# A change to a kernel

A Trainium2 kernel in raw Bass. Each change is traced through the code before it is run; then its result is given, and at the end why.

## The inputs

The reference program's inputs, by name, type and shape:

~~~text
x: float32 [4, 128, 64, 64]
L0_conv_g_w: float32 [64, 128]
L0_conv_g_b: float32 [64]
L0_conv_theta_w: float32 [64, 128]
L0_conv_theta_b: float32 [64]
L0_conv_phi_w: float32 [64, 128]
L0_conv_phi_b: float32 [64]
L0_conv_W_w: float32 [128, 64]
L0_conv_W_b: float32 [128]
L1_conv_Wq: float32 [128, 128]
L1_conv_bq: float32 [128]
L1_conv_Wk: float32 [128, 128]
L1_conv_bk: float32 [128]
L1_conv_Wv: float32 [128, 128]
L1_conv_bv: float32 [128]
~~~

## The kernel

This version passes the check below. Parts that the changes do not touch are left out, as marked.

~~~python
from contextlib import ExitStack
import concourse.bass as bass
from concourse import mybir
ALU = mybir.AluOpType
ACT = mybir.ActivationFunctionType
AX = mybir.AxisListType
F32 = mybir.dt.float32
F32R = mybir.dt.float32r
P = 128
QB = 512
KT = 128
TPG = 2
GC = TPG * QB
SUB = QB // P
P_BUFS = 8
LAG = 3
BATCH = 2
# ... lines 18 to 32 stand in the diff
ROW_AT = 15
# ... lines 34 to 57 stand in the diff
    B, C, N = x.shape
    IC = P // 2
    assert C == P and 2 * IC == P and N % (2 * QB) == 0
    BLOCKS = N // QB
# ... lines 62 to 75 stand in the diff
        def sem(name):
            return ctx.enter_context(nc.semaphore(name))
        mid = nc.dram_tensor("mid", [B, C, N], F32, kind="Internal").ap()
        scores = ctx.enter_context(nc.psum_tensor("scores", [P, 2, GC], F32))
# ... lines 80 to 91 stand in the diff
        p_lo = sb("p_lo", [P, 2, GC], F32R)
        mid_new = sb("mid_new", [P, 2, QB])
        x_kv = sb("x_kv", [P, QB])
# ... lines 95 to 99 left out
        whole = sb("whole", [P, QB])
# ... lines 101 to 111 left out
        part, at = {}, 0
# ... lines 113 to 115 left out
        wt_theta, wt_phi, wt_g, wt_out = part["wt_theta"], part["wt_phi"], part["wt_g"], part["wt_out"]
        wt_q, wk, wt_v, idt = part["wt_q"], part["wk"], part["wt_v"], part["idt"]
# ... lines 118 to 121 left out
        TH_B, PHI_B, OUT_B, Q_B, K_B, V_B, K_S = (vec[:, i:i + 1] for i in range(7))
# ... lines 123 to 126 left out
        s_ones = sem("s_ones")
        s_small = sem("s_small")
        s_vec = sem("s_vec")
        s_x0 = [sem(f"s_x0_{k}") for k in range(X_PARTS)]
# ... lines 131 to 136 stand in the diff
        h_k, l_k = sem("h_k"), sem("l_k")
        s_k_hi = sem("s_k_hi")
        p_v, h_v, l_v = sem("p_v"), sem("h_v"), sem("l_v")
# ... lines 140 to 142 left out
        s_reduced = sem("s_reduced")
# ... lines 144 to 147 left out
        s_shifted = sem("s_shifted")
        s_scores = sem("s_scores")
        s_whole = sem("s_whole")
# ... lines 151 to 161 left out
        s_done = sem("s_done")
        s_mid = sem("s_mid")
        s_stored = sem("s_stored")
        def cols(t, i, n=QB):
            return t[:, bass.ds(i * n, n)] if not isinstance(i, int) else t[:, i * n:(i + 1) * n]
        def image(t, b):
            return t[b] if isinstance(b, int) else t[bass.ds(b, 1)].rearrange("a c n -> (a c) n")
        def settle(eng):
# ... lines 170 to 195 stand in the diff
            return g * GROUPS + s + 3
        def probs_free(eng, g, s):
            eng.wait_ge(s_used, g * GROUPS + s + 1)
            eng.wait_ge(s_plus, added(g, s - P_BUFS) if s >= P_BUFS else g * ADDS + s + 1)
        def shifted(nth, s):
            return nth * GROUPS + s + 1
# ... lines 202 to 206 left out
        def add(eng, layer, g, parity, s):
# ... lines 208 to 210 left out
            if s == 1:
                eng.tensor_tensor(sums[:, parity], probs[:, 0], probs[:, 1], ALU.add).then_inc(s_plus, 1)
                return
            eng.wait_ge(s_plus, added(g, s - 1))
            eng.tensor_tensor(sums[:, parity], sums[:, parity], probs[:, s % P_BUFS],
                              ALU.add).then_inc(s_plus, 1)
# ... lines 217 to 226 stand in the diff
        block = ctx.enter_context(nc.Block())
        @block.sync
        def _(sp):
            sp.dma_start(const_sb[:], consts).then_inc(s_const, 16)
            for k in range(X_PARTS):
                sp.dma_start(probs[:, k], cols(x[0], k, GC)).then_inc(s_x0[k], 16)
                if k == 0:
                    sp.dma_start(x_q[:], cols(image(x, 0), 0)).then_inc(s_xq, 16)
            def load_q(g, layer, b, i):
                sp.wait_ge(p_q, g)
                if layer == 1:
                    sp.wait_ge(s_mid, (b * BLOCKS + i) * 16 + 48)
                settle(sp)
                sp.dma_start(x_q[:], cols(image((x, mid)[layer], b), i)).then_inc(s_xq, 16)
            def load_residual(g, layer, b, i):
                sp.wait_ge(s_done, g + 2)
                settle(sp)
                sp.dma_start(x_res[:], cols(image((x, mid)[layer], b), i)).then_inc(s_xres, 16)
            def store_mid(b, i, parity):
                settle(sp)
                sp.dma_start(cols(image(mid, b), i), mid_new[:, parity]).then_inc(s_mid, 16)
# ... lines 248 to 277 stand in the diff
            sp.wait_ge(s_mid, 16 * B * BLOCKS + 32)
        @block.tensor
        def _(pe):
            mm = nc.tensor.matmul
            def project(place, w, src, done):
                mm(place, w, src, start=True, stop=True).then_inc(done, 1)
            def project_keys(place, w, src, done):
                width = w.shape[1]
                for k in range(TPC):
                    last = mm(place[:, k * width:(k + 1) * width], src[:, k * KT:(k + 1) * KT], w,
                              start=True, stop=True)
                last.then_inc(done, 1)
# ... lines 290 to 329 stand in the diff
                    lo = v_lo[:, s // TPG, h * KT:(h + 1) * KT]
                    at = slice(h * QB, (h + 1) * QB)
                    mm(acc_out[:, parity], hi, p_hi[:, n, at], start=False, stop=False)
# ... lines 333 to 339 stand in the diff
                for s in range(first, first + BATCH):
# ... lines 341 to 353 stand in the diff
                pe.wait_ge(s_whole, whole_of(g, s))
                for h in range(TPG):
                    tile = s * TPG + h
                    p = probs[:, s % P_BUFS, h * QB:(h + 1) * QB]
                    last = mm(acc_out[:, parity], cols(v_vals, tile, KT), p,
# ... lines 359 to 373 stand in the diff
                for t in range(SUB):
                    last = mm(acc_out[:, parity, 2 * t:2 * t + 2], total[:, t * P:(t + 1) * P], ones[:, 0:2],
                              start=True, stop=True)
                last.then_inc(s_den, 1)
# ... lines 378 to 381 left out
            def out_projection(g, parity):
                pe.wait_ge(s_norm, g + 1)
                mm(acc_out[:, parity], wt_out, o_sb[:], start=True, stop=True).then_inc(s_wy, 1)
# ... lines 385 to 390 left out
            def first_pieces(c):
                if c == 0:
                    pe.wait_ge(h_q, 1)
                pe.wait_ge(l_phi, c + 2)
# ... lines 395 to 401 stand in the diff
                    pe.wait_ge(h_g, c - 1)
# ... lines 403 to 408 left out
            first_pieces(BLOCKS - 1)
# ... lines 410 to 420 stand in the diff
                    t, c = pieces[m]
                    if m == 0:
# ... lines 423 to 460 stand in the diff
                            denominators(g, parity)
# ... lines 462 to 464 left out
                    if s == RDEN_AT and st.prev is not None:
# ... lines 466 to 507 stand in the diff
                if bias is None:
                    return nc.scalar.activation(dst, src, ACT.Copy)
                return nc.scalar.activation(dst, src, ACT.Identity, bias=bias, scale=scale)
            def scaled(dst, src, scale):
                return nc.scalar.activation(dst, src, ACT.Copy, scale=scale)
            def take_q_whole(g, layer, src):
                act.wait_ge(p_q, g + 1)
                if not (isinstance(g, int) and g == 0):
                    act.wait_ge(l_q, g)
# ... lines 517 to 533 stand in the diff
                copy(v_hi[:, bass.ds(c, 1)] if not isinstance(c, int) else v_hi[:, c:c + 1],
                     src[:, TPG * KT:].unsqueeze(1))
                copy(cols(v_vals, c), src).then_inc(h_v, 1)
            def shift_to_row(layer, g, parity):
                act.wait_ge(s_row, g + 1)
                if layer == 0:
                    act.wait_ge(l_q, g + 1)
                    copy(qry_b[0:IC, parity], acc_out[0:IC, parity]).then_inc(s_row_sb, 1)
                else:
                    copy(shift_rows[:, parity], acc_out[:, parity]).then_inc(s_row_sb, 1)
# ... lines 544 to 560 left out
            def probs_direct(g, s):
                act.wait_ge(s_scores, g * GROUPS + s + 1)
                probs_free(act, g, s)
                nc.scalar.activation(probs[:, s % P_BUFS], scores[:, s % 2], ACT.Exp,
                                     scale=SCALES[0]).then_inc(s_whole, 1)
            act.wait_ge(s_const, 16)
            act.wait_ge(s_vec, 2)
            take_q_whole(0, 0, rough[:, 0:QB])
            take_q_hi(0, 0, rough[:, 0:QB])
# ... lines 570 to 592 stand in the diff
                        act.wait_ge(s_scores, (st.g + 1) * GROUPS)
                        take_q_hi(st.next_q[0], st.parity, two_banks(1))
                    if st.layer == 1:
# ... lines 596 to 631 stand in the diff
                t, c = piece
                dve.wait_ge(s_rough, n + 1)
                nc.vector.reduce_max(piece_max[:, t, c:c + 1], src, AX.X).then_inc(s_reduced, 1)
            def shift(g, parity):
                dve.wait_ge(s_reduced, (g + 1) * PIECES + 1)
# ... lines 637 to 689 left out
            nc.vector.tensor_copy(K_S, rough[:, 0:1]).then_inc(s_vec, 1)
            nc.vector.tensor_tensor(OUT_B, rough[:, QB:QB + 1], vec[:, 7:8], ALU.add).then_inc(s_vec, 1)
            dve.wait_ge(s_vec, 2)
            for m, piece in enumerate(pieces):
# ... lines 694 to 700 stand in the diff
                        layer, g, nth, parity = before(st)
                        if s == DEN_AT + 1:
                            reciprocals(g, parity)
                        if s == RDEN_AT + 1:
# ... lines 705 to 711 stand in the diff
                    if st.nxt is not None:
                        for _ in range(min(at[s], 2)):
# ... lines 714 to 718 left out
                if st.ends:
                    add(dve, st.layer, st.g, st.parity, GROUPS - 2)
                    add(dve, st.layer, st.g, st.parity, GROUPS - 1)
                    fold(dve, st.g, st.parity)
# ... lines 723 to 734 stand in the diff
                nc.gpsimd.tensor_tensor(dst, w, rd(hi), ALU.subtract).then_inc(done, 1)
            def split_q(g, parity, first=False):
                pool.wait_ge(h_q, g + 1)
# ... lines 738 to 750 stand in the diff
                lo_part(v_lo[:, at], cols(v_vals, 2 * c + 1, TPG * KT).unsqueeze(1), v_hi[:, at], l_v)
            def split_probs(g, nth, s):
# ... lines 753 to 764 stand in the diff
                        add(pool, st.layer, st.g, st.parity, s)
                    if s == FOLD_AT and st.prev is not None:
# ... lines 767 to 783 stand in the diff
    import concourse.bacc as bacc
# ... lines 785 to 817 left out
~~~

## The check

Each version is built for the chip and then run in the instruction-level simulator with its race detector on. The run must end, and the outputs must be finite and agree with the reference within bounds. A version can fail by a data race, a semaphore race, a deadlock, NaN or inf, wrong values, a read of memory that it has not written, or a refusal by the build. The simulator fills memory that was never written with NaN and refuses most reads of bytes that still belong to an earlier tile. The race detector takes semaphore waits and drains, with what follows from them, as order. Queue order serves between TensorE's matmuls and transposes, except in the row-tile case below; on another engine it does not order a compute instruction's write after an earlier compute instruction's read, whatever the distance. It also counts as data races, when nothing orders them, two engines on one PSUM bank and 32-partition quadrant, reads included; two matmuls from different row tiles of one tiling mode into one bank and quadrant; and two Pool instructions in which different Q7 cores both read or both write the same 16 partitions, the cores being counted from each operand's start partition. A wait on an engine's compute instruction covers its earlier compute instructions. Most reads of SBUF or PSUM bytes last written under another tensor's name are refused, padding included.

## Change 1, to the kernel above

~~~diff
--- before.py
+++ after.py
@@ -18,15 +18,17 @@
 BATCH_AT = 1
 PIECES_AT = [[3 if s in three else 2 if s < 14 else 0 for s in range(16)]
              for three in ((7, 8, 11, 13), (7, 8, 10, 12))]
-TURN_PIECES_AT = [2] * 14 + [0, 0]
 TAKE_AT = 3
 FOLD_AT = 1
 DEN_AT = 5
 RDEN_AT = 8
 OUT_AT = 10
 FINISH_AT = (11, 9)
-PHI_AT, G_AT = 9, 11
+PHI_AT, G_AT = (11, 9), (13, 11)
+OPEN_PHI_AT, OPEN_G_AT = 2, 4
 K_AT, V_AT = 11, 11
+LATE_V_AT = 10
+LATE_V_FIRST = 5
 NEXT_Q_AT = 14
 Q_LO_AT = 5
 DIAG_AT = 14
@@ -34,24 +36,37 @@
 K_LO_AT = 12
 V_LO_AT = 14
 HALVED = (1, 3, 5, 9, 11, 13)
+class Stage:
+    def __init__(self, t, layer, b, keys, prev=None, prev_nth=None, prev_b=None, prepares=None, made=None,
+                 made_keys=None, prepared_before=None, nxt=None, opening=False, late_values=False):
+        self.t, self.layer, self.b, self.keys = t, layer, b, keys
+        self.prev, self.prev_nth, self.prev_b = prev, prev_nth, prev_b
+        self.prepares, self.made, self.made_keys = prepares, made, made_keys
+        self.prepared_before, self.nxt = prepared_before, nxt
+        self.opening, self.late_values = opening, late_values
 class Step:
-    def __init__(self, layer, b, i, i_known, prev, nxt, more, blocks, pieces_per_block):
-        self.layer, self.b, self.i, self.prev, self.nxt = layer, b, i, prev, nxt
+    def __init__(self, stage, i, i_known, blocks, pieces_per_block):
+        self.stage, self.layer, self.b, self.i, self.i_known = stage, stage.layer, stage.b, i, i_known
         self.parity = i_known % 2
-        self.g = b * (2 * blocks) + layer * blocks + i
-        self.nth = b * blocks + i
-        self.turn = nxt == 1 and layer == 0
-        self.ends = self.turn or nxt is None
+        self.g = stage.t * blocks + i
+        self.nth = self.b * blocks + i
+        self.opens = i_known == 0
+        self.prev = stage.prev if self.opens else self.layer
+        self.prev_nth = stage.prev_nth if self.opens else self.nth - 1
+        self.prev_b = stage.prev_b if self.opens else self.b
+        self.prev_i = blocks - 1 if self.opens else i - 1
+        last = i_known == blocks - 1
+        self.nxt = self.layer if not last else stage.nxt[0] if stage.nxt else None
+        self.nxt_b = self.b if not last else stage.nxt[1] if stage.nxt else None
+        self.nxt_keys = stage.keys if not last else stage.nxt[2] if stage.nxt else None
+        self.new_keys = last
+        self.ends = self.nxt is None
         self.pieces = (self.g + 1) * pieces_per_block
         self.next_q = None
         if i_known < blocks - 2:
-            self.next_q = (layer, b, i + 2)
-        elif more and layer == 1:
-            self.next_q = (0, b + 1, i_known + 2 - blocks)
-        elif i_known == blocks - 2 and layer == 0:
-            self.next_q = (1, b, 0)
-        self.kv = layer == 0 and i_known > 0
-        self.phi_g = layer == 1 and more
+            self.next_q = (self.layer, self.b, i + 2)
+        elif stage.nxt:
+            self.next_q = (stage.nxt[0], stage.nxt[1], i_known + 2 - blocks)
 CONST_PARTS = (("wt_theta", P), ("wt_phi", P), ("wt_g", P // 2), ("wt_out", P), ("wt_q", P), ("wk", P),
                ("wt_v", P), ("idt", P), ("vec", 8), ("g_bias", 2))
 def build(nc, x, consts, out):
@@ -62,14 +77,13 @@
     TILES = N // KT
     GROUPS = TILES // TPG
     PIECES = SUB * BLOCKS
-    assert all(GROUPS == len(a) and sum(a) == PIECES for a in PIECES_AT) and PIECES == sum(TURN_PIECES_AT) + SUB
+    assert all(GROUPS == len(a) and sum(a) == PIECES for a in PIECES_AT)
     assert BLOCKS == 8 and LAG == 3
     ADDS = GROUPS - 1
     TPC = QB // KT
     SCALES = (1.0, float(C) ** -0.5)
     X_PARTS = 4
     pieces = [(t, c) for c in range(BLOCKS) for t in range(SUB)]
-    last_pieces = pieces[-SUB:]
     with ExitStack() as ctx:
         def sb(name, shape, dt=F32):
             return ctx.enter_context(nc.sbuf_tensor(name, shape, dt))
@@ -80,12 +94,11 @@
         rough = ctx.enter_context(nc.psum_tensor("rough", [P, GC], F32))
         acc_out = ctx.enter_context(nc.psum_tensor("acc_out", [P, 2, QB], F32))
         query_max = rough[:, 0:SUB]
-        phi_a = sb("phi_a", [P, N], F32R)
-        phi_b = sb("phi_b", [P, N], F32R)
-        k_hi = sb("k_hi", [P, N], F32R)
-        k_lo = sb("k_lo", [P, N], F32R)
+        keys_a = [sb(f"keys_a{n}", [P, N], F32R) for n in range(2)]
+        keys_b = [sb(f"keys_b{n}", [P, N], F32R) for n in range(2)]
         g_vals = sb("g_vals", [P, N // 2])
         v_vals = sb("v_vals", [P, N])
+        g_first = v_vals[:, 0:N // 2]
         v_hi = sb("v_hi", [P, BLOCKS, TPG * KT], F32R)
         v_lo = sb("v_lo", [P, BLOCKS, TPG * KT], F32R)
         p_hi = sb("p_hi", [P, 2, GC], F32R)
@@ -131,6 +144,7 @@
         s_xkv = sem("s_xkv")
         s_xq = sem("s_xq")
         s_xres = sem("s_xres")
+        s_late = sem("s_late")
         p_q, h_q, l_q = sem("p_q"), sem("h_q"), sem("l_q")
         p_phi, h_phi, l_phi = sem("p_phi"), sem("h_phi"), sem("l_phi")
         p_g, h_g = sem("p_g"), sem("h_g")
@@ -170,26 +184,32 @@
             eng.sem_inc(s_settled[eng], 1)
         def rd(ap):
             return ap.bitcast(F32)
-        def run_layer(eng, b, layer, prev, more, block):
+        def run_stage(eng, stage, block):
             def step(i, i_known):
-                nxt = layer if i_known < BLOCKS - 1 else (1 if layer == 0 else 0 if more else None)
-                st = Step(layer, b, i, i_known, layer if i_known else prev, nxt, more,
-                          BLOCKS, PIECES)
-                block(st)
+                block(Step(stage, i, i_known, BLOCKS, PIECES))
             step(0, 0)
             with eng.Fori(0, 2) as j:
                 step(2 * j + 1, 1)
                 step(2 * j + 2, 2)
             for i in range(5, BLOCKS):
                 step(i, i)
-        def run_all(eng, turn, block):
-            run_layer(eng, 0, 0, None, True, block)
-            with eng.Fori(0, B - 1) as b:
-                turn(b)
-                run_layer(eng, b, 1, None, True, block)
-                run_layer(eng, b + 1, 0, 1, True, block)
-            turn(B - 1)
-            run_layer(eng, B - 1, 1, None, False, block)
+        def run_all(eng, block):
+            last = BLOCKS - 1
+            run_stage(eng, Stage(0, 0, 0, keys=0, prepares="phi", made=1, made_keys=1, nxt=(0, 1, 1), opening=True), block)
+            run_stage(eng, Stage(1, 0, 1, keys=1, prev=0, prev_nth=last, prev_b=0, prepares="kv", made=0,
+                                 made_keys=0, prepared_before="phi", nxt=(1, 0, 0)), block)
+            with eng.Fori(0, B - 2) as b:
+                run_stage(eng, Stage(2 * b + 2, 1, b, keys=0, prev=0, prev_nth=(b + 1) * BLOCKS + last, prev_b=b + 1,
+                                     prepares="phi", made=b + 2, made_keys=1, prepared_before="kv",
+                                     nxt=(0, b + 2, 1)), block)
+                run_stage(eng, Stage(2 * b + 3, 0, b + 2, keys=1, prev=1, prev_nth=b * BLOCKS + last,
+                                     prev_b=b, prepares="kv", made=b + 1, made_keys=0, prepared_before="phi",
+                                     nxt=(1, b + 1, 0)), block)
+            run_stage(eng, Stage(2 * B - 2, 1, B - 2, keys=0, prev=0, prev_nth=(B - 1) * BLOCKS + last, prev_b=B - 1,
+                                 prepares="late", made=B - 1, made_keys=1, prepared_before="kv",
+                                 nxt=(1, B - 1, 1)), block)
+            run_stage(eng, Stage(2 * B - 1, 1, B - 1, keys=1, prev=1, prev_nth=(B - 2) * BLOCKS + last, prev_b=B - 2,
+                                 late_values=True), block)
         def added(g, s):
             return g * ADDS + max(s, 1) + P_BUFS
         def whole_of(g, s):
@@ -217,10 +237,7 @@
         def halved(nth, s):
             return nth * len(HALVED) + HALVED.index(s) + 1
         def before(st):
-            nth = st.nth - 1
-            return st.prev, st.g - 1, nth, 1 - st.parity
-        def end_of_layer0(b):
-            return 0, b * (2 * BLOCKS) + BLOCKS - 1, b * BLOCKS + BLOCKS - 1, 1
+            return st.prev, st.g - 1, st.prev_nth, 1 - st.parity
         def two_banks(m):
             return cols(rough, m % 2)
         four_banks = (rough[:, 0:QB], rough[:, QB:GC], acc_out[:, 0], acc_out[:, 1])
@@ -248,30 +265,65 @@
             def store_out(b, i):
                 settle(sp)
                 sp.dma_start(cols(image(out, b), i), result[:]).then_inc(s_stored, 16)
+            def load_kv(st, layer, c):
+                if layer == 1:
+                    sp.wait_ge(s_mid, (st.stage.made * BLOCKS + c) * 16 + 48)
+                settle(sp)
+                sp.dma_start(x_kv[:], cols(image((x, mid)[layer], st.stage.made), c)).then_inc(s_xkv, 16)
+            def phi_read(chunks):
+                sp.wait_ge(p_phi, chunks)
+                sp.wait_ge(p_g, chunks)
+            def kv_read(chunks):
+                sp.wait_ge(h_k, chunks)
+                sp.wait_ge(p_v, chunks)
+            def k_read(chunks):
+                sp.wait_ge(h_k, chunks)
+            def load_late(c, n):
+                settle(sp)
+                sp.dma_start(g_vals[:, 0:n * QB], mid[B - 1][:, c * QB:(c + n) * QB]).then_inc(s_late, 16)
+            def load_prep(st):
+                kind, made = st.stage.prepares, st.stage.made
+                if kind is None:
+                    return
+                if st.stage.opening:
+                    if st.opens:
+                        sp.wait_ge(l_phi, BLOCKS + 1)
+                        load_kv(st, 0, 0)
+                    elif st.i_known < BLOCKS - 1:
+                        phi_read(BLOCKS + st.i + 1)
+                        load_kv(st, 0, st.i + 1)
+                else:
+                    if not st.opens:
+                        (phi_read if kind == "phi" else kv_read if kind == "kv" else k_read)(made * BLOCKS + st.i)
+                    elif st.stage.prepared_before == "kv":
+                        kv_read((made if kind == "late" else made - 1) * BLOCKS)
+                    else:
+                        phi_read((made + 2) * BLOCKS)
+                    load_kv(st, 0 if kind == "phi" else 1, st.i)
             def block_program(st):
-                if st.phi_g:
-                    sp.wait_ge(p_phi, (st.b + 1) * BLOCKS + st.i)
-                    sp.wait_ge(p_g, (st.b + 1) * BLOCKS + st.i)
-                    settle(sp)
-                    sp.dma_start(x_kv[:], cols(image(x, st.b + 1), st.i)).then_inc(s_xkv, 16)
+                load_prep(st)
                 if st.next_q:
                     load_q(st.g + 2, *st.next_q)
                 if st.prev is not None:
                     sp.wait_ge(s_done, st.g + 2)
-                    if st.prev != st.layer:
-                        store_out(st.b - 1, BLOCKS - 1)
-                    elif st.prev == 1:
-                        store_out(st.b, st.i - 1)
+                    if st.prev == 1:
+                        store_out(st.prev_b, st.prev_i)
                     else:
-                        store_mid(st.b, st.i - 1, 1 - st.parity)
+                        store_mid(st.prev_b, st.prev_i, 1 - st.parity)
                 load_residual(st.g, st.layer, st.b, st.i)
-            def turn(b):
-                _, g, _, parity = end_of_layer0(b)
-                load_q(g + 2, 1, b, 1)
-                sp.wait_ge(s_done, g + 3)
-                store_mid(b, BLOCKS - 1, parity)
+                if st.stage.opening and st.opens:
+                    phi_read(BLOCKS + 1)
+                    load_kv(st, 0, 1)
+                if st.stage.prepares == "late" and st.i_known == BLOCKS - 2:
+                    load_late(0, LATE_V_FIRST - 1)
+                if st.stage.prepares == "late" and st.i_known == BLOCKS - 1:
+                    k_read(B * BLOCKS)
+                    load_kv(st, 1, LATE_V_FIRST - 1)
+                if st.stage.late_values and st.opens:
+                    sp.wait_ge(p_v, (B - 1) * BLOCKS + LATE_V_FIRST - 1)
+                    load_late(LATE_V_FIRST, BLOCKS - LATE_V_FIRST)
             load_q(1, 0, 0, 1)
-            run_all(sp, turn, block_program)
+            run_all(sp, block_program)
             sp.wait_ge(s_done, 2 * B * BLOCKS + 2)
             store_out(B - 1, BLOCKS - 1)
             sp.wait_ge(s_stored, 16 * B * BLOCKS + 16)
@@ -290,40 +342,41 @@
             def next_queries(g, layer, place):
                 pe.wait_ge(s_xq, 16 * g + 16)
                 project(place, (wt_theta, wt_q)[layer], x_q[:], p_q)
-            def rough_piece(layer, parity, piece, place):
+            def rough_piece(keys, parity, piece, place):
                 t, c = piece
-                keys = (phi_a, k_hi)[layer]
                 mm(place, qry_a[:, parity, t * P:(t + 1) * P], cols(keys, c), start=True, stop=True).then_inc(s_rough, 1)
             def shift_row(g, parity):
                 pe.wait_ge(s_diag, g + 1)
                 pe.wait_ge(s_done, g + 1)
                 mm(acc_out[:, parity], ones_r[:], diag[:, parity], start=True, stop=True).then_inc(s_row, 1)
-            def score_group(layer, prev, g, nth, last_nth, parity, s):
-                if layer == 1 and s >= 2:
-                    pe.wait_ge(s_shifted, shifted(nth, s - 2))
-                elif s < 2 and prev == 1:
-                    pe.wait_ge(s_shifted, shifted(last_nth, GROUPS + s - 2))
+            def score_group(st, s):
+                if st.layer == 1 and s >= 2:
+                    pe.wait_ge(s_shifted, shifted(st.nth, s - 2))
+                elif s < 2 and st.prev == 1:
+                    pe.wait_ge(s_shifted, shifted(st.prev_nth, GROUPS + s - 2))
                 else:
-                    pe.wait_ge(s_whole, whole_of(g, s - 2))
+                    pe.wait_ge(s_whole, whole_of(st.g, s - 2))
+                hi, lo = keys_a[st.stage.keys], keys_b[st.stage.keys]
+                g, parity = st.g, st.parity
                 qa, qb = qry_a[:, parity], qry_b[:, parity]
                 for h in range(TPG):
                     k = slice((s * TPG + h) * KT, (s * TPG + h + 1) * KT)
                     place = scores[:, s % 2, h * QB:(h + 1) * QB]
-                    if layer == 0:
-                        mm(place, phi_a[:, k], qa, start=True, stop=False)
+                    if st.layer == 0:
+                        mm(place, hi[:, k], qa, start=True, stop=False)
                         if s == 0 and h == 0:
                             pe.wait_ge(s_row_sb, g + 1)
-                        last = mm(place, phi_b[:, k], qb, start=False, stop=True)
+                        last = mm(place, lo[:, k], qb, start=False, stop=True)
                     else:
-                        mm(place, k_hi[:, k], qa, start=True, stop=False)
-                        mm(place, k_lo[:, k], qa, start=False, stop=False)
+                        mm(place, hi[:, k], qa, start=True, stop=False)
+                        mm(place, lo[:, k], qa, start=False, stop=False)
                         if s == 0 and h == 0:
                             pe.wait_ge(l_q, g + 1)
-                        last = mm(place, k_hi[:, k], qb, start=False, stop=True)
+                        last = mm(place, hi[:, k], qb, start=False, stop=True)
                 last.then_inc(s_scores, 1)
-            def halved_values(b, g, nth, parity, s):
+            def halved_values(late, b, g, nth, parity, s):
                 pe.wait_ge(s_p_lo, halved(nth, s))
-                pe.wait_ge(l_v, (b + 1) * BLOCKS)
+                pe.wait_ge(l_v, b * BLOCKS + s // TPG + 1 if late else (b + 1) * BLOCKS)
                 n = HALVED.index(s) % 2
                 for h in range(TPG):
                     hi = v_hi[:, s // TPG, h * KT:(h + 1) * KT]
@@ -333,7 +386,7 @@
                     mm(acc_out[:, parity], hi, p_lo[:, n, at], start=False, stop=False)
                     last = mm(acc_out[:, parity], lo, p_hi[:, n, at], start=False, stop=False)
                 last.then_inc(s_used, 1)
-            def value_batch(g, parity, first):
+            def value_batch(vals, g, parity, first):
                 if first == 0:
                     pe.wait_ge(s_done, g + 1)
                     pe.wait_ge(s_row_sb, g + 1)
@@ -341,13 +394,15 @@
                     pe.wait_ge(s_whole, whole_of(g, s))
                     for h in range(TPG):
                         p = probs[:, s % P_BUFS, h * QB:(h + 1) * QB]
-                        last = mm(acc_out[h * IC:(h + 1) * IC, parity], cols(g_vals, s * TPG + h, IC), p,
+                        last = mm(acc_out[h * IC:(h + 1) * IC, parity], cols(vals, s * TPG + h, IC), p,
                                   start=s == 0, stop=s == GROUPS - 1)
                     last.then_inc(s_used, 1)
-            def value_group(b, g, nth, parity, s):
+            def value_group(late, b, g, nth, parity, s):
                 if s in HALVED:
-                    halved_values(b, g, nth, parity, s)
+                    halved_values(late, b, g, nth, parity, s)
                     return
+                if late and s % TPG == 0:
+                    pe.wait_ge(h_v, b * BLOCKS + s // TPG + 1)
                 if s == 0:
                     pe.wait_ge(s_done, g + 1)
                     pe.wait_ge(s_row_sb, g + 1)
@@ -359,15 +414,17 @@
                               start=tile == 0, stop=tile == TILES - 1)
                 last.then_inc(s_used, 1)
             def values(st, s):
+                late = st.stage.late_values
                 if s < LAG and st.prev == 1:
-                    value_group(st.b if st.layer == 1 else st.b - 1, st.g - 1, st.nth - 1, 1 - st.parity,
+                    value_group(late and not st.opens, st.prev_b, st.g - 1, st.prev_nth, 1 - st.parity,
                                 GROUPS + s - LAG)
                 if s == BATCH_AT and st.prev == 0:
-                    value_batch(st.g - 1, 1 - st.parity, GROUPS - BATCH)
+                    first = st.stage.opening or (st.opens and st.layer == 0)
+                    value_batch(g_first if first else g_vals, st.g - 1, 1 - st.parity, GROUPS - BATCH)
                 if s >= LAG and st.layer == 1:
-                    value_group(st.b, st.g, st.nth, st.parity, s - LAG)
+                    value_group(late, st.b, st.g, st.nth, st.parity, s - LAG)
                 if s > BATCH and s % BATCH == BATCH_AT and st.layer == 0:
-                    value_batch(st.g, st.parity, s - BATCH - BATCH_AT)
+                    value_batch(g_first if st.stage.opening else g_vals, st.g, st.parity, s - BATCH - BATCH_AT)
             def denominators(g, parity):
                 pe.wait_ge(s_y, g + 1)
                 pe.wait_ge(s_fold, g + 1)
@@ -395,7 +452,7 @@
                 for m in range(c * SUB, (c + 1) * SUB):
                     if m >= SUB:
                         pe.wait_ge(s_reduced, m - SUB + 2)
-                    rough_piece(0, 0, pieces[m], four_banks[m % SUB])
+                    rough_piece(keys_a[0], 0, pieces[m], four_banks[m % SUB])
             for c in range(BLOCKS):
                 if c >= 2:
                     pe.wait_ge(h_phi, c - 1)
@@ -410,11 +467,12 @@
             shift_row(0, 0)
             pe.wait_ge(s_reduced, PIECES + 1)
             next_queries(1, 0, rough[:, 0:QB])
-            pe.wait_ge(s_ones, 1)
+            pe.wait_ge(s_ones, 2)
             pe.wait_ge(h_g, BLOCKS)
             def block_program(st):
-                at = TURN_PIECES_AT if st.turn else PIECES_AT[st.layer]
+                at = PIECES_AT[st.layer]
                 free_bank = acc_out[:, 1 - st.parity]
+                stage = st.stage
                 m = 0
                 def piece():
                     nonlocal m
@@ -423,38 +481,47 @@
                         pe.wait_ge(h_q, st.g + 2)
                         if st.prev is None:
                             pe.wait_ge(s_diag, st.g + 1)
-                    if t == 0 and st.turn:
-                        pe.wait_ge(s_k_hi, st.b * BLOCKS + c + 1)
-                    if t == 0 and st.layer == 1 and st.nxt == 0:
-                        pe.wait_ge(l_phi, (st.b + 1) * BLOCKS + c + 2)
+                    if t == 0 and st.new_keys and st.nxt == 1:
+                        pe.wait_ge(s_k_hi, st.nxt_b * BLOCKS + c + 1)
+                    if t == 0 and st.new_keys and st.nxt == 0:
+                        pe.wait_ge(l_phi, st.nxt_b * BLOCKS + c + 2)
                     pe.wait_ge(s_reduced, st.pieces + m)
-                    rough_piece(st.nxt, 1 - st.parity, pieces[m], two_banks(m))
+                    rough_piece(keys_a[st.nxt_keys], 1 - st.parity, pieces[m], two_banks(m))
                     m += 1
+                def project_phi(c, n):
+                    pe.wait_ge(s_xkv, 16 * n + 16)
+                    pe.wait_ge(s_done, st.g + 2)
+                    project(free_bank, wt_phi, x_kv[:], p_phi)
+                def project_g(c):
+                    pe.wait_ge(h_phi, stage.made * BLOCKS + c + 1)
+                    project_keys(free_bank, wt_g, x_kv[:], p_g)
                 for s in range(GROUPS):
-                    if st.layer == 1 and st.prev is None:
-                        if s == 1:
-                            pe.wait_ge(h_q, st.g + 2)
+                    if s == 0 and st.opens and st.layer == 0 and st.prev is not None:
+                        pe.wait_ge(h_g, (st.b + 1) * BLOCKS)
+                    if s == 0 and st.opens and st.layer == 1:
+                        pe.wait_ge(l_k, (st.b + 1) * BLOCKS + 1)
+                        if not stage.late_values:
                             pe.wait_ge(h_v, (st.b + 1) * BLOCKS)
-                        if s == GROUPS - TPC // TPG:
-                            pe.wait_ge(l_k, (st.b + 1) * BLOCKS + 1)
-                    if s == 0 and st.layer == 0 and st.prev == 1:
-                        pe.wait_ge(h_g, (st.b + 1) * BLOCKS)
                     pieces_first = st.layer == 0 and s > 0 and s % BATCH != BATCH_AT
                     if pieces_first:
                         for _ in range(min(at[s], 2)):
                             piece()
-                    score_group(st.layer, st.prev, st.g, st.nth, st.nth - 1, st.parity, s)
+                    score_group(st, s)
                     if st.nxt is not None and not pieces_first:
                         for _ in range(min(at[s], 2)):
                             piece()
-                    if s == ROW_AT and st.nxt is not None and not st.turn:
-                        if st.kv:
-                            pe.wait_ge(h_v, st.nth)
-                        if st.phi_g:
-                            pe.wait_ge(h_g, (st.b + 1) * BLOCKS + st.i + 1)
+                    if s == ROW_AT and st.nxt is not None:
+                        if stage.prepares == "kv":
+                            pe.wait_ge(h_v, stage.made * BLOCKS + st.i + 1)
+                        if stage.opening and st.i_known < BLOCKS - 1:
+                            pe.wait_ge(h_g, BLOCKS + st.i + 2)
+                        if stage.prepares == "phi" and not stage.opening:
+                            pe.wait_ge(h_g, stage.made * BLOCKS + st.i + 1)
+                        if stage.prepares == "late" and st.new_keys:
+                            pe.wait_ge(h_v, stage.made * BLOCKS + LATE_V_FIRST)
+                        if stage.late_values and st.opens:
+                            pe.wait_ge(h_v, B * BLOCKS)
                         shift_row(st.g + 1, 1 - st.parity)
-                    if s == 0 and st.layer == 1 and st.prev is None:
-                        shift_row(st.g, st.parity)
                     if st.prev is not None:
                         layer, g, nth, parity = before(st)
                         if s == DEN_AT:
@@ -466,42 +533,49 @@
                         reciprocal_rows(st.g - 1, 1 - st.parity)
                     if st.nxt is not None and at[s] == 3:
                         piece()
-                    if s == PHI_AT and st.phi_g:
-                        n = (st.b + 1) * BLOCKS + st.i
-                        pe.wait_ge(s_xkv, 16 * (n - BLOCKS) + 16)
+                    if stage.opening and st.opens:
+                        if s == OPEN_PHI_AT:
+                            project_phi(0, 0)
+                        if s == OPEN_G_AT:
+                            project_g(0)
+                    if stage.prepares == "phi" and not (stage.opening and st.new_keys):
+                        c, n = (st.i + 1, st.i + 1) if stage.opening else (st.i, st.g)
+                        if s == PHI_AT[st.prev or 0]:
+                            project_phi(c, n)
+                        if s == G_AT[st.prev or 0]:
+                            project_g(c)
+                    if s == V_AT and stage.prepares == "kv":
+                        pe.wait_ge(s_xkv, 16 * st.g + 16)
                         pe.wait_ge(s_done, st.g + 2)
-                        project(free_bank, wt_phi, x_kv[:], p_phi)
-                    if s == G_AT and st.phi_g:
-                        pe.wait_ge(h_phi, (st.b + 1) * BLOCKS + st.i + 1)
-                        project_keys(free_bank, wt_g, x_kv[:], p_g)
-                    if s == V_AT and st.kv:
-                        pe.wait_ge(s_done, st.g + 2)
-                        project_keys(free_bank, wt_v, mid_new[:, 1 - st.parity], p_v)
+                        project_keys(free_bank, wt_v, x_kv[:], p_v)
+                    if stage.prepares == "late" and st.new_keys and LATE_V_AT <= s < LATE_V_AT + LATE_V_FIRST:
+                        c = s - LATE_V_AT
+                        if c == 0:
+                            pe.wait_ge(s_done, st.g + 2)
+                            pe.wait_ge(s_late, 16)
+                        else:
+                            pe.wait_ge(h_v, stage.made * BLOCKS + c)
+                        if c == LATE_V_FIRST - 1:
+                            pe.wait_ge(s_xkv, 16 * st.g + 32)
+                        src = cols(g_vals, c) if c < LATE_V_FIRST - 1 else x_kv[:]
+                        project_keys(free_bank, wt_v, src, p_v)
+                    if stage.late_values and st.opens and LATE_V_AT <= s < LATE_V_AT + BLOCKS - LATE_V_FIRST:
+                        c = s - LATE_V_AT
+                        if c == 0:
+                            pe.wait_ge(s_done, st.g + 2)
+                            pe.wait_ge(s_late, 32)
+                        else:
+                            pe.wait_ge(h_v, st.b * BLOCKS + LATE_V_FIRST + c)
+                        project_keys(free_bank, wt_v, cols(g_vals, c), p_v)
                     if s == NEXT_Q_AT and st.next_q:
                         pe.wait_ge(s_reduced, st.pieces + PIECES + 1)
                         next_queries(st.g + 2, st.next_q[0], two_banks(1))
                 if st.ends:
-                    if st.layer == 0:
-                        value_batch(st.g, st.parity, GROUPS - BATCH)
-                    else:
-                        for s in range(GROUPS - LAG, GROUPS):
-                            value_group(st.b, st.g, st.nth, st.parity, s)
-                    if st.turn:
-                        pe.wait_ge(s_whole, whole_of(st.g, GROUPS - 1))
-                        next_queries(st.g + 2, 1, scores[:, 1, 0:QB])
+                    for s in range(GROUPS - LAG, GROUPS):
+                        value_group(False, st.b, st.g, st.nth, st.parity, s)
                     denominators(st.g, st.parity)
                     reciprocal_rows(st.g, st.parity)
-                    if st.layer == 0:
-                        out_projection(st.g, st.parity)
-            def turn(b):
-                _, g, nth, parity = end_of_layer0(b)
-                pe.wait_ge(s_done, g + 3)
-                pe.wait_ge(s_k_hi, nth + 1)
-                pe.wait_ge(s_reduced, (g + 2) * PIECES - SUB + 1)
-                for t, piece in enumerate(last_pieces):
-                    rough_piece(1, 1 - parity, piece, four_banks[t])
-                project_keys(scores[:, 1, QB:GC], wt_v, mid_new[:, parity], p_v)
-            run_all(pe, turn, block_program)
+            run_all(pe, block_program)
         @block.scalar
         def _(act):
             def copy(dst, src, bias=None, scale=1.0):
@@ -517,17 +591,17 @@
                 copy(q_whole[:], src, (TH_B, Q_B)[layer])
             def take_q_hi(layer, parity, src):
                 copy(qry_a[:, parity], src, (TH_B, Q_B)[layer]).then_inc(h_q, 1)
-            def take_phi(n, c, src, buf):
+            def take_phi(n, keys, c, src, buf):
                 act.wait_ge(p_phi, n + 1)
                 copy(buf[0:IC], src[0:IC], PHI_B[0:IC])
-                copy(cols(phi_b, c)[IC:P], src[IC:P], PHI_B[IC:P])
-                copy(cols(phi_a, c), src, PHI_B).then_inc(h_phi, 1)
-            def take_g(n, c, src):
+                copy(cols(keys_b[keys], c)[IC:P], src[IC:P], PHI_B[IC:P])
+                copy(cols(keys_a[keys], c), src, PHI_B).then_inc(h_phi, 1)
+            def take_g(n, vals, c, src):
                 act.wait_ge(p_g, n + 1)
-                copy(cols(g_vals, c, TPC * IC), src[:, 0:TPC * IC]).then_inc(h_g, 1)
-            def make_k(n, c, src):
+                copy(cols(vals, c, TPC * IC), src[:, 0:TPC * IC]).then_inc(h_g, 1)
+            def make_k(n, keys, c, src):
                 act.wait_ge(l_k, n + 1)
-                copy(cols(k_hi, c), src, K_B, K_S).then_inc(s_k_hi, 1)
+                copy(cols(keys_a[keys], c), src, K_B, K_S).then_inc(s_k_hi, 1)
                 copy(whole[:], src, K_B, K_S).then_inc(h_k, 1)
             def take_v(n, c, src):
                 act.wait_ge(p_v, n + 1)
@@ -570,23 +644,37 @@
             for c in range(BLOCKS):
                 if c >= 2:
                     act.wait_ge(l_phi, c)
-                take_phi(c, c, scores[:, c % 2, 0:QB], (whole, x_kv)[c % 2])
-                take_g(c, c, scores[:, c % 2, QB:GC])
+                take_phi(c, 0, c, scores[:, c % 2, 0:QB], (whole, x_kv)[c % 2])
+                take_g(c, g_first, c, scores[:, c % 2, QB:GC])
             shift_to_row(0, 0, 0)
             take_q_whole(1, 0, rough[:, 0:QB])
             take_q_hi(0, 1, rough[:, 0:QB])
             def block_program(st):
                 free_bank = acc_out[:, 1 - st.parity]
+                stage = st.stage
+                def prepare_phi(c, s, phi_at, g_at):
+                    n = stage.made * BLOCKS + c
+                    if s == phi_at + 1:
+                        act.wait_ge(l_phi, n + 1)
+                        if st.opens and not stage.opening:
+                            act.wait_ge(l_k, (stage.made - 1) * BLOCKS + 1)
+                        take_phi(n, stage.made_keys, c, free_bank, whole)
+                    if s == g_at + 1:
+                        take_g(n, g_vals, c, free_bank)
+                def prepare_k(s):
+                    if s == K_AT:
+                        act.wait_ge(s_xkv, 16 * st.g + 16)
+                        if st.opens and stage.prepares == "kv":
+                            act.wait_ge(l_phi, (stage.made + 2) * BLOCKS + 1)
+                        make_k(stage.made * BLOCKS + st.i, stage.made_keys, st.i, x_kv[:])
                 for s in range(GROUPS):
                     if s == GROUPS - 1 and st.next_q:
                         take_q_whole(st.g + 2, st.next_q[0], two_banks(1))
-                    if s == ROW_AT and st.nxt is not None and not st.turn:
+                    if s == ROW_AT and st.nxt is not None:
                         shift_to_row(st.nxt, st.g + 1, 1 - st.parity)
                     if s == TAKE_AT and st.prev is not None:
                         layer, g, _, parity = before(st)
                         take_output(g, parity)
-                    if s == 0 and st.layer == 1 and st.prev is None:
-                        shift_to_row(1, st.g, st.parity)
                     if st.layer == 0:
                         probs_direct(st.g, s)
                     if s == GROUPS - 1 and st.next_q:
@@ -596,36 +684,25 @@
                         probs_shifted(st.g, st.nth, s)
                     if s in (DEN_AT + 1, DEN_AT + 2) and st.prev is not None:
                         reciprocal_diag(st.g - 1, s - DEN_AT - 1)
-                    if st.phi_g:
-                        n = (st.b + 1) * BLOCKS + st.i
-                        if s == PHI_AT + 1:
-                            act.wait_ge(l_k, (st.b + 1) * BLOCKS + 1)
-                            act.wait_ge(l_phi, n + 1)
-                            take_phi(n, st.i, free_bank, whole)
-                        if s == G_AT + 1:
-                            take_g(n, st.i, free_bank)
-                    if st.kv:
-                        n, c = st.nth - 1, st.i - 1
-                        if s == K_AT:
-                            act.wait_ge(s_done, st.g + 2)
-                            act.wait_ge(l_phi, (st.b + 1) * BLOCKS + 1)
-                            make_k(n, c, mid_new[:, 1 - st.parity])
-                        if s == V_AT + 1:
-                            take_v(n, c, free_bank)
+                    if stage.opening and st.opens:
+                        prepare_phi(0, s, OPEN_PHI_AT, OPEN_G_AT)
+                    if stage.prepares == "phi" and not (stage.opening and st.new_keys):
+                        prepare_phi(st.i + 1 if stage.opening else st.i, s, PHI_AT[st.prev or 0], G_AT[st.prev or 0])
+                    if stage.prepares in ("kv", "late"):
+                        prepare_k(s)
+                    if s == V_AT + 1 and stage.prepares == "kv":
+                        take_v(stage.made * BLOCKS + st.i, st.i, free_bank)
+                    if stage.prepares == "late" and st.new_keys and LATE_V_AT < s <= LATE_V_AT + LATE_V_FIRST:
+                        c = s - LATE_V_AT - 1
+                        take_v(stage.made * BLOCKS + c, c, free_bank)
+                    if stage.late_values and st.opens and LATE_V_AT < s <= LATE_V_AT + BLOCKS - LATE_V_FIRST:
+                        c = s - LATE_V_AT - 1 + LATE_V_FIRST
+                        take_v(st.b * BLOCKS + c, c, free_bank)
                 if st.ends:
                     take_output(st.g, st.parity)
-                if st.turn:
-                    take_q_whole(st.g + 2, 1, scores[:, 1, 0:QB])
-                    take_q_hi(1, st.parity, scores[:, 1, 0:QB])
-                if st.ends:
                     reciprocal_diag(st.g, 0)
                     reciprocal_diag(st.g, 1)
-            def turn(b):
-                _, g, nth, parity = end_of_layer0(b)
-                act.wait_ge(s_done, g + 3)
-                make_k(nth, BLOCKS - 1, mid_new[:, parity])
-                take_v(nth, BLOCKS - 1, scores[:, 1, QB:GC])
-            run_all(act, turn, block_program)
+            run_all(act, block_program)
         @block.vector
         def _(dve):
             def reduce_piece(n, piece, src):
@@ -694,7 +771,7 @@
                 reduce_piece(m, piece, four_banks[m % SUB])
             shift(0, 0)
             def block_program(st):
-                at = TURN_PIECES_AT if st.turn else PIECES_AT[st.layer]
+                at = PIECES_AT[st.layer]
                 m = 0
                 for s in range(GROUPS):
                     if st.prev is not None:
@@ -705,7 +782,7 @@
                             normalise(layer, g, nth, parity)
                         if s == FINISH_AT[layer]:
                             finish(layer, g, nth, parity)
-                    if s == DIAG_AT and st.nxt is not None and not st.turn:
+                    if s == DIAG_AT and st.nxt is not None:
                         shift(st.g + 1, 1 - st.parity)
                     if st.layer == 1:
                         shift_scores(st.g, st.nth, st.parity, s)
@@ -723,12 +800,7 @@
                     reciprocals(st.g, st.parity)
                     normalise(st.layer, st.g, st.nth, st.parity)
                     finish(st.layer, st.g, st.nth, st.parity)
-            def turn(b):
-                _, g, _, parity = end_of_layer0(b)
-                for t, piece in enumerate(last_pieces):
-                    reduce_piece((g + 2) * PIECES - SUB + t, piece, four_banks[t])
-                shift(g + 1, 1 - parity)
-            run_all(dve, turn, block_program)
+            run_all(dve, block_program)
         @block.gpsimd
         def _(pool):
             def lo_part(dst, w, hi, done):
@@ -738,13 +810,13 @@
                 if not first:
                     pool.wait_ge(s_whole, whole_of(g - 1, -1))
                 lo_part(qry_b[:, parity], q_whole[:], qry_a[:, parity], l_q)
-            def split_phi(n, c, buf):
+            def split_phi(n, keys, c, buf):
                 pool.wait_ge(h_phi, n + 1)
-                at = cols(phi_a, c)[0:IC]
+                at = cols(keys_a[keys], c)[0:IC]
                 lo_part(at, buf[0:IC], at, l_phi)
-            def split_k(n, c):
+            def split_k(n, keys, c):
                 pool.wait_ge(h_k, n + 1)
-                lo_part(cols(k_lo, c), whole[:], cols(k_hi, c), l_k)
+                lo_part(cols(keys_b[keys], c), whole[:], cols(keys_a[keys], c), l_k)
             def split_v(n, c):
                 pool.wait_ge(h_v, n + 1)
                 at = bass.ds(c, 1) if not isinstance(c, int) else slice(c, c + 1)
@@ -753,12 +825,17 @@
                 n = HALVED.index(s) % 2
                 pool.wait_ge(s_whole, whole_of(g, s))
                 lo_part(p_lo[:, n], probs[:, s % P_BUFS], p_hi[:, n], s_p_lo)
-            nc.gpsimd.memset(phi_b[0:IC, :].bitcast(F32), 1.0 / IC).then_inc(s_ones, 1)
+            for n in range(2):
+                nc.gpsimd.memset(keys_b[n][0:IC, :].bitcast(F32), 1.0 / IC).then_inc(s_ones, 1)
             split_q(0, 0, first=True)
             for c in range(BLOCKS):
-                split_phi(c, c, (whole, x_kv)[c % 2])
+                split_phi(c, 0, c, (whole, x_kv)[c % 2])
             def block_program(st):
+                stage = st.stage
                 for s in range(GROUPS):
+                    if stage.late_values and st.opens and LATE_V_AT + 1 < s <= LATE_V_AT + 1 + BLOCKS - LATE_V_FIRST:
+                        c = s - LATE_V_AT - 2 + LATE_V_FIRST
+                        split_v(st.b * BLOCKS + c, c)
                     if st.layer == 1 and s in HALVED:
                         split_probs(st.g, st.nth, s)
                     if s < GROUPS - 2 or not st.ends:
@@ -767,17 +844,21 @@
                         fold(pool, st.g - 1, 1 - st.parity)
                     if s == Q_LO_AT and st.nxt is not None:
                         split_q(st.g + 1, 1 - st.parity)
-                    if s == PHI_AT + 1 and st.phi_g:
-                        split_phi((st.b + 1) * BLOCKS + st.i, st.i, whole)
-                    if s == K_LO_AT and st.kv:
-                        split_k(st.nth - 1, st.i - 1)
-                    if s == V_LO_AT and st.kv:
-                        split_v(st.nth - 1, st.i - 1)
-            def turn(b):
-                _, _, nth, _ = end_of_layer0(b)
-                split_k(nth, BLOCKS - 1)
-                split_v(nth, BLOCKS - 1)
-            run_all(pool, turn, block_program)
+                    if stage.opening and st.opens and s == OPEN_PHI_AT + 1:
+                        split_phi(BLOCKS, stage.made_keys, 0, whole)
+                    if s == PHI_AT[st.prev or 0] + 1 and stage.prepares == "phi" and not (stage.opening and st.new_keys):
+                        c = st.i + 1 if stage.opening else st.i
+                        split_phi(stage.made * BLOCKS + c, stage.made_keys, c, whole)
+                    if s == K_LO_AT and stage.prepares in ("kv", "late"):
+                        split_k(stage.made * BLOCKS + st.i, stage.made_keys, st.i)
+                    if s == V_LO_AT and stage.prepares == "kv":
+                        split_v(stage.made * BLOCKS + st.i, st.i)
+                    if stage.prepares == "late" and st.new_keys and LATE_V_AT + 1 <= s < LATE_V_AT + LATE_V_FIRST:
+                        c = s - LATE_V_AT - 1
+                        split_v(stage.made * BLOCKS + c, c)
+                if stage.prepares == "late" and st.new_keys:
+                    split_v(stage.made * BLOCKS + LATE_V_FIRST - 1, LATE_V_FIRST - 1)
+            run_all(pool, block_program)
 def kernel(x, L0_conv_g_w, L0_conv_g_b, L0_conv_theta_w, L0_conv_theta_b, L0_conv_phi_w, L0_conv_phi_b,
            L0_conv_W_w, L0_conv_W_b, L1_conv_Wq, L1_conv_bq, L1_conv_Wk, L1_conv_bk, L1_conv_Wv, L1_conv_bv):
     import numpy as np
~~~

### Trace

**Step 1. The diff, hunk by hunk.**
- Constants: `TURN_PIECES_AT` goes; `PHI_AT`, `G_AT` become pairs; `OPEN_*`, `LATE_V_AT = 10`, `LATE_V_FIRST = 5` arrive.
- `Stage` and `Step` replace the turn logic; g becomes `stage.t * blocks + i`.
- Buffers: `phi_a/phi_b/k_hi/k_lo` become `keys_a[0..1]`, `keys_b[0..1]`; `g_first` is the lower half of `v_vals`. New semaphore `s_late`.
- `run_all`: stages interleave layer 0 of one image with layer 1 of another.
- SP: `load_kv`, `load_prep`, `load_late` fill `x_kv` and `g_vals`.
- PE: key sets per stage, late value waits, projections into `free_bank`, new `h_v`/`h_g` waits before `shift_row`.
- ACT, DVE, Pool: turn functions removed; `take_phi`, `take_g`, `make_k`, `take_v`, `split_*` moved into stages.

**Step 2. Sizes.** `assert BLOCKS == 8` with QB = 512 gives N = 4096, TILES = 32, GROUPS = 16. Four [P, N] F32R tensors are replaced by four of the same size, and `g_first` allocates nothing. SBUF use does not grow. `PIECES_AT` sums to 14·2 + 4 = 32 = PIECES, so the assertion holds.

**Step 3. Do the `1.0 / IC` values in `keys_b` survive?** Pool fills rows 0:IC of both sets, and PE now waits `s_ones` for 2. Stage 0 uses set 0 for layer 0. Stage 1 uses set 1 and overwrites set 0 with keys of layer 1. Every later layer-0 stage has `keys=1`; only the "late" stage overwrites `keys_b[1]`, after the last layer-0 scores. The set assignment closes the question.

**Step 4. `x_kv` counts.** Stage 0 loads chunks 0 and 1 in step 0, then chunk i+1 in steps 1 to 6: eight loads. `project_phi(c, n)` waits `16 * n + 16`, so chunk 1 needs 32, the second load. Later steps, up to the late stage, load once each, giving g+1 loads by step g, which matches `16 * st.g + 16`. The extra load in the last late step brings `16 * st.g + 32`, as PE waits for chunk 4. Counts agree.

**Step 5. Opening step, free bank `acc_out[:, 1]`.** PE projects phi chunk 0 at s = 2 and g at s = 4; ACT takes g at s = 5. At s = 11 phi chunk 1 overwrites that bank. `project_phi` itself waits only for `s_xkv` and `s_done`, and the load waits only for `p_g`, which does not show that ACT has read the bank. Is the read ordered? `score_group` at s = 11 waits `whole_of(st.g, 9)`, an increment of ACT's s = 9 activation, which follows its s = 5 copy. The check's rule covers earlier instructions, so the bank is free.

**Step 6. `g_first` against `v_vals`.** Stage 1 step 0 reads the last g batch at s = 1, and `take_v` writes `v_vals` chunk 0 at s = 12. PE issues the V projection at s = 11, behind that batch and behind `pe.wait_ge(s_done, st.g + 2)`; `act.wait_ge(p_v, n + 1)` follows. Ordered.

**Step 7. `g_vals` as late staging.** `load_late(0, 4)` fills 4·512 = 2048 columns, the whole tensor, in step 6 of stage 2B−2. The last g batch was read in step 0, and SP has since waited `s_done`. The second `load_late` waits `p_v` ≥ (B−1)·8 + 4, covering the four reads. Ordered.

**Step 8. Late values, step 7 of stage 2B−2, in engine order.** Here `made = B − 1`, `new_keys` is true and `st.nxt` is 1. PE projects under `LATE_V_AT <= s < LATE_V_AT + LATE_V_FIRST`, so s = 10, 11, 12, 13, 14 give c = 0 to 4. Chunk c ≥ 1 first waits `h_v` ≥ made·8 + c.

ACT takes under `LATE_V_AT < s <= LATE_V_AT + LATE_V_FIRST`, with `c = s - LATE_V_AT - 1`: s = 11, 12, 13, 14, 15 give c = 0 to 4. For c = 0, PE projects at s = 10 and ACT takes at s = 11, raising `h_v` to made·8 + 1; PE's c = 1 at s = 11 then proceeds. At s = 14, PE projects chunk 4 after `h_v` ≥ made·8 + 4, supplied by ACT at s = 14. So far it advances.

**Step 9. The same step at s = 15.** `ROW_AT = 15`. PE's block reads `pe.wait_ge(h_v, stage.made * BLOCKS + LATE_V_FIRST)` and then `shift_row(st.g + 1, 1 - st.parity)`. It therefore needs made·8 + 5 before raising `s_row` to st.g + 2.

Which ACT instruction supplies the fifth increment? `take_v` for c = 4, in ACT's s = 15 iteration, near the bottom of the loop body. Above it in that body stands `if s == ROW_AT and st.nxt is not None:` followed by `shift_to_row(st.nxt, st.g + 1, 1 - st.parity)`. Its first line is `act.wait_ge(s_row, g + 1)`, here st.g + 2.

ACT runs its stream in order, so chunk 4's `take_v` is not reached until `s_row` is st.g + 2. PE does not issue that row until chunk 4's `take_v` has finished. The two waits form a cycle.

**Step 10. Can another increment break it?** Is `h_v` ahead by one? `split_v` waits n + 1 for chunk n and the "kv" stage waits `made * BLOCKS + st.i + 1` after taking chunk i, so increments match chunks; before this, `h_v` is made·8 + 4. `take_v` holds the only printed increment. Is `s_row` ahead? The prologue's `shift_row(0, 0)` yields 1, and each step adds one for the next g, so entering s = 15 it is st.g + 1. Neither count has slack. An ACT instruction earlier in s = 15, `take_q_whole`, depends on the query projection at s = 14 and does not alter this.

The Pool engine's `split_v` for chunk 4 sits after its loop and also waits on `h_v`; it cannot help.

**Step 11. Remaining places.** The final stage projects three chunks at s = 10 to 12 and takes them at s = 11 to 13, before row time, so it has no such cycle. "kv" takes V at s = 12 and phi takes g by s = 14, both before s = 15. The last-step key pieces for chunk 7 start at s = 12, after `make_k` at s = 11. Some helper lines are left out, such as the initial value of `s_done`; the cycle does not use them.

**Step 12. Weighing.** No earlier race was found in the traced bank, key and staging reuse. The cycle between ACT's `s_row` wait and PE's `h_v` wait occurs on every schedule that reaches the last step of the late stage. The forecast is a deadlock there, with ACT and PE stopped and the other engines waiting behind them.

Verdict before the run: it deadlocks (chance of passing: 4 in 100).

### Result

The version deadlocked.

~~~text
DeadlockException: Deadlock detected!
simulate(): machine quiescent with 11 timeline(s) still parked — deadlock:
  Core 0: PE waits for ACT, ACT waits for PE.
  The program has branches, so an instruction said to be still to come may never run.
  Core 0: PE is stuck at I-11183 (EventSemaphore, just before kernel.py:351): h_v (Sem125) is 28 and must be >= 29. ACT I-17322 (Activation, kernel.py:583) would add 1, but comes 4 instructions after I-17315, where ACT is stuck; 3 more instructions would add to it.
  Core 0: ACT is stuck at I-17315 (Activation, kernel.py:583): s_row (Sem134) is 56 and must be >= 57. PE I-11184 (Matmult, kernel.py:351) would add 1, but comes 1 instruction after I-11183, where PE is stuck; 5 more instructions would add to it.
  Core 0: SP is stuck at I-1001 (EventSemaphore, just before kernel.py:267): s_done (Sem150) is 57 and must be >= 58. DVE I-23560 (TensorScalarPtr, kernel.py:754) would add 1, but comes 52 instructions after I-23466, where DVE is stuck; 6 more instru
~~~

## Trying a fix

Steps 9 and 10 found it: h_v 28 against PE's 29 and s_row 56 against ACT's 57 give B = 4, g = 55. The DVE line is cut. Chunk 4 must be taken before `ROW_AT`; starting one iteration earlier moves all users together.

~~~diff
--- before.py
+++ after.py
@@ -28,5 +28,5 @@
 OPEN_PHI_AT, OPEN_G_AT = 2, 4
 K_AT, V_AT = 11, 11
-LATE_V_AT = 10
+LATE_V_AT = 9
 LATE_V_FIRST = 5
 NEXT_Q_AT = 14
~~~

ACT takes chunk 4 at s = 14, so the fifth `h_v` increment precedes its `s_row` wait. Chunk 4 is projected at s = 13, after groups 8 and 9 were read at 11 and 12. The bank is claimed at s = 9, where `PHI_AT` for a previous layer 1 already claims it behind `s_done`. Both late stages follow layer 1 there. The risk is a second fault, hidden so far, in the final stage or left-out lines. Chance of passing: 84 in 100.

The patched version passed the check.

The run confirms that the build accepts the patch and that the deadlock is gone, with no race hidden behind it; the patched version was not run on a chip. It cures the fault and gives up no wait. "Chunk 4 must be taken before `ROW_AT`" is too strict: a take at s = 15 above `shift_to_row` would also break the cycle. "Moves all users together" is too wide: Pool's `split_v` for chunk 4 stays after its loop, where its wait on `h_v` still keeps it behind the take. That groups 8 and 9 are read at s = 11 and 12 rests on the printed body of `values`; its call is in left-out lines and is taken to come once in each iteration. In "The DVE line is cut", the line is SP's; DVE is only named in it.

## Why change 1 failed

The rule comes from the code and the message: an engine meets its waits in stream order, so two streams never move when each waits for an increment that the other holds behind its own wait, and nothing else supplies it. Before the change, ACT took V at s = 12, ahead of its row wait, and the last chunk in `turn`, with no row wait in between.

A chip would hang too (not run): the cycle is in the emitted waits, and the Trainium skill's page on debugging hangs lists unsatisfiable semaphore waits as a usual cause.

The trace in hindsight. The forecast of a deadlock was right, and by the real cause. Steps 8, 9 and 10 decided it, and they hold.

Step 3 has one false statement, "only the "late" stage overwrites `keys_b[1]`". The phi stages also write it, through `copy(cols(keys_b[keys], c)[IC:P], ...)` with `made_keys=1`; only rows 0:IC, which hold the `1.0 / IC` values, are left to the late stage. Step 5's "the load waits only for `p_g`" leaves out the wait on `p_phi` in `phi_read`; neither wait shows ACT's read, so the step's conclusion stands.

The result bears out step 11 on the left-out lines: the cycle in the message rests on `h_v` and `s_row` alone.

To carry over. When work spread over loop slots is moved, write out the slots around each handshake on both engines, the last slot too: a consumer's increment must come before that engine's own wait in the handshake, if the other engine needs that increment before it can raise what the wait counts.
